# Raw five-engine conditioned attention: moving the conditioning-token projections for the last two head groups into the opening row-maxima phase, and ordering the first score tiles after them

A Trainium2 kernel in raw Bass, reviewed for correctness before it was run.

## The reference

~~~python
import numpy as np
import jax
import jax.numpy as jnp
def _softmax(x, axis=-1):
    return jax.nn.softmax(x, axis=axis)
def _gelu(x):
    return jax.nn.gelu(x, approximate=True)
def _silu(x):
    return jax.nn.silu(x)
def _sigmoid(x):
    return jax.nn.sigmoid(x)
def _layernorm(x, axis=-1, eps=1e-05):
    m = jnp.mean(x, axis=axis, keepdims=True)
    v = jnp.var(x, axis=axis, keepdims=True)
    return (x - m) / jnp.sqrt(v + eps)
def _scatter_add(tgt, idx, src, axis=0):
    return tgt.at[idx].add(src)
def _segment_sum(src, seg, n):
    return jax.ops.segment_sum(src, seg, n)
kernel_name = 'mk_cond_resid_d1_seqx_r2_6301cc'
def setup_inputs(seed: int=0):
    np.random.seed(seed)
    _w = jnp.asarray
    def _rec_inputs():
        import jax
        import jax.numpy as jnp
        _rk = jax.random.key(seed)
        x = -0.0002928 + 1 * jax.random.normal(jax.random.fold_in(_rk, 1), (8, 512, 512), jnp.float32)
        _lenS = 512 - jax.random.randint(jax.random.fold_in(_rk, 7), (8,), 0, max(1, 512 // 4) + 1, jnp.int32)
        _lenS2 = 512 - jax.random.randint(jax.random.fold_in(_rk, 8), (8,), 0, max(1, 512 // 4) + 1, jnp.int32)
        cond_1024 = 0.0061147 + 1.02565 * jax.random.normal(jax.random.fold_in(_rk, 11), (8, 512), jnp.float32)
        return (x, cond_1024)
    x, cond_1024 = _rec_inputs()
    def _L0_cond_setup():
        import jax, jax.numpy as jnp
        import numpy as np
        D_MODEL = 512
        NUM_HEADS = 16
        HEAD_DIM = D_MODEL // NUM_HEADS
        def _split_heads(t):
            B, S, _ = t.shape
            return t.reshape(B, S, NUM_HEADS, HEAD_DIM).transpose(0, 2, 1, 3)
        key = jax.random.key(seed)
        ks = jax.random.split(key, 8)
        B, S = (4, 512)
        scale = 1.0 / np.sqrt(D_MODEL)
        return {'x': jax.random.normal(ks[0], (B, S, D_MODEL), jnp.float32), 'tokens': jax.random.normal(ks[1], (B, 1, D_MODEL), jnp.float32), 'Wq': jax.random.normal(ks[2], (D_MODEL, D_MODEL), jnp.float32) * scale, 'bq': jnp.zeros((D_MODEL,), jnp.float32), 'Wk': jax.random.normal(ks[3], (D_MODEL, D_MODEL), jnp.float32) * scale, 'bk': jnp.zeros((D_MODEL,), jnp.float32), 'Wv': jax.random.normal(ks[4], (D_MODEL, D_MODEL), jnp.float32) * scale, 'bv': jnp.zeros((D_MODEL,), jnp.float32)}
    _L0_cond_all = _L0_cond_setup()
    _L0_cond_in = {k: v for k, v in _L0_cond_all.items() if k in ('Wq', 'bq', 'Wk', 'bk', 'Wv', 'bv')}
    del _L0_cond_all
    return {'x': x, 'cond_1024': cond_1024, 'L0_cond_Wq': _L0_cond_in['Wq'], 'L0_cond_bq': _L0_cond_in['bq'], 'L0_cond_Wk': _L0_cond_in['Wk'], 'L0_cond_bk': _L0_cond_in['bk'], 'L0_cond_Wv': _L0_cond_in['Wv'], 'L0_cond_bv': _L0_cond_in['bv']}
def reference(x, cond_1024, L0_cond_Wq, L0_cond_bq, L0_cond_Wk, L0_cond_bk, L0_cond_Wv, L0_cond_bv):
    import jax
    import jax.numpy as jnp
    def _L0_cond_ref(x, tokens, Wq, bq, Wk, bk, Wv, bv):
        import jax, jax.numpy as jnp
        import numpy as np
        D_MODEL = 512
        NUM_HEADS = 16
        HEAD_DIM = D_MODEL // NUM_HEADS
        def _split_heads(t):
            B, S, _ = t.shape
            return t.reshape(B, S, NUM_HEADS, HEAD_DIM).transpose(0, 2, 1, 3)
        Q = _split_heads(x @ Wq.T + bq)
        K = _split_heads(x @ Wk.T + bk)
        V = _split_heads(x @ Wv.T + bv)
        tQ = _split_heads(tokens @ Wq.T + bq)
        tK = _split_heads(tokens @ Wk.T + bk)
        cQ = Q + tQ
        cK = K + tK
        scores = jnp.einsum('bhqd,bhkd->bhqk', cQ, cK) / jnp.sqrt(jnp.float32(HEAD_DIM))
        attn = jax.nn.softmax(scores, axis=-1)
        out = jnp.einsum('bhqk,bhkd->bhqd', attn, V)
        B, H, S, hd = out.shape
        return out.transpose(0, 2, 1, 3).reshape(B, S, D_MODEL)
    x = x + _L0_cond_ref(x, cond_1024[:, None, :], L0_cond_Wq, L0_cond_bq, L0_cond_Wk, L0_cond_bk, L0_cond_Wv, L0_cond_bv)
    return x
_drawn_inputs = setup_inputs
def setup_inputs(seed=0):
    import zlib
    import numpy as np
    out = dict(_drawn_inputs(seed))
    spreads = {'L0_cond_bq': (0.0, 0.38), 'L0_cond_bk': (0.0, 0.8), 'L0_cond_bv': (0.0, 0.1)}
    factors = {}
    for name, (base, spread) in spreads.items():
        noise = np.random.default_rng([zlib.crc32(name.encode()), seed]).standard_normal(out[name].shape)
        drawn = base * np.exp(spread * noise) if base else spread * noise
        out[name] = jnp.asarray(drawn.astype(out[name].dtype))
    for name, factor in factors.items():
        out[name] = (out[name] * factor).astype(out[name].dtype)
    return out
~~~

## The kernel before

This version failed with a data race:

~~~text
PsumBankConflict: PSUM bank conflict (core 0): DVE READ(bank2) and the earlier PE WRITE(bank2) both use PSUM bank 2, partitions 0-31, and nothing orders them: the earlier instruction is PE instruction #228 and engine DVE is only synchronized with PE instructions through #215. Two engines may not access one 2048-byte PSUM bank within the same 32-partition quadrant at the same time, reads included and whether or not their bytes overlap (here partitions 0-127 on PE and 0-127 on DVE): the bank is one single-ported RAM per partition and the hardware does not arbitrate. On trn2 the NEFF runs to completion and NRT reports TRAINIUM_NC_ERROR_TYPE_PSUM_COLLISION (NRT_EXEC_COMPLETED_WITH_ERR, code 1004), a colliding read can return corrupted data and a colliding Activation or DVE write is mostly dropped; measured for every pairing of a PE write, an Activation read or write and a DVE read or write in one block, clean across quadrants and across banks. Order the two with a semaphore wait, or put them on different banks. (neuron-cc's scheduler fences such pairs, in a pass concourse does not run; Tile serializes the accesses to each PSUM bank.)
Prior Instruction I-418 :  PE Matmult wait:S[p_ks]>=1 out=[dt.float32@bank2_set:[[512, 128], [1, 512]]] in=[dt.float32r@Qs_set:[[6144, 98], [1, 512]], dt.float32r@Ks_set:[[6144, 98], [1, 128]]] start_tensor_calc=True stop_tensor_calc=True tile_size=(128, 128) tile_position=(0, 0)  update:S[t_st]++1
[cut]
~~~

~~~python
from contextlib import ExitStack
import concourse.bass as bass
from concourse import mybir
F32 = mybir.dt.float32
F32R = mybir.dt.float32r
ALU = mybir.AluOpType
ACT = mybir.ActivationFunctionType
AXX = mybir.AxisListType.X
P = 128
B, S, D = 8, 512, 512
H, HD = 16, 32
KC = D // P
G = B * KC
NSLOT = 3
NB = 3
SLOTS = 16
SCALE = float(HD) ** -0.5
FIN = 5
MAX_LEAD = 7
PROJ = (3, 3, 3, 3, 2, 0, 3, 3, 3, 3, 3, 3, 0, 1, 2, 1)
LATE_VALUES, EARLY_VALUES = 5, 12
TURN_AT = 11
V_AT, X_AT, Q_HI_AT, K_HI_AT = 4, 5, 10, 17
Q_LO_AT, K_LO_AT = 12, 18
FINISH_AT = (6, 6, 7, 8, 9)
def cond_attention(nc, xT, condT, wqT, wkT, wvT, biasT, outT):
    with ExitStack() as ctx:
        def sb(name, shape, dt=F32):
            return ctx.enter_context(nc.sbuf_tensor(name, shape, dt))
        def sem(name):
            return ctx.enter_context(nc.semaphore(name))
        Qs = sb("Qs", [P, NSLOT, 4, S], F32R)
        Ks = sb("Ks", [P, NSLOT, 4, S], F32R)
        Pt = sb("Pt", [P, KC, 4, S])
        A = sb("A", [P, 4, S])
        Wh = sb("Wh", [P, 3, KC, D], F32R)
        Wl = sb("Wl", [P, 3, KC, D], F32R)
        Xh = sb("Xh", [P, 2, KC, S], F32R)
        Xl = sb("Xl", [P, 2, KC, S], F32R)
        V = sb("V", [P, 2, KC, D])
        xr = sb("xr", [P, 2, S])
        hi = sb("hi", [P, 2, S], F32R)
        lo = sb("lo", [P, 2, S], F32R)
        res = sb("res", [P, S])
        rr = sb("rr", [P, S])
        ot = sb("ot", [P, S])
        rc = sb("rc", [P, 16])
        mf = sb("mf", [P, 2, 16])
        mx = sb("mx", [P, 2, 32], F32R)
        mt = sb("mt", [P, 2, 32])
        ones = sb("ones", [P, HD])
        cT = sb("cT", [P, KC, B])
        Ch = sb("Ch", [P, KC, B], F32R)
        Cl = sb("Cl", [P, KC, B], F32R)
        bqk = sb("bqk", [P, 3, KC])
        b2 = sb("b2", [P, 2, KC])
        tb = sb("tb", [P, 2, KC, B])
        bank = [ctx.enter_context(nc.psum_tensor(f"bank{i}", [P, 512], F32)) for i in range(8)]
        MXB = bank[0:2]
        STB = bank[2:4]
        OB = bank[4]
        RB = bank[5:8]
        d_c = sem("d_c")
        d_w = [[sem(f"d_w{i}{kc}") for kc in range(KC)] for i in range(3)]
        d_x0 = [sem(f"d_x0{kc}") for kc in range(KC)]
        d_x = [sem(f"d_x{i}") for i in range(2)]
        d_st = [[sem(f"d_st{i}{qk}") for qk in range(2)] for i in range(NSLOT)]
        d_mr = [sem(f"d_mr{i}") for i in range(2)]
        d_res = sem("d_res")
        d_out = sem("d_out")
        p_ks = sem("p_ks")
        p_w = sem("p_w")
        p_x = sem("p_x")
        p_mh = sem("p_mh")
        p_ml = sem("p_ml")
        p_a = sem("p_a")
        a_c = sem("a_c")
        a_w = sem("a_w")
        a_wv = sem("a_wv")
        a_x = sem("a_x")
        a_hi = sem("a_hi")
        a_v = sem("a_v")
        a_e = sem("a_e")
        v_c = sem("v_c")
        v_cl = sem("v_cl")
        v_b2 = sem("v_b2")
        v_tb = sem("v_tb")
        v_w = sem("v_w")
        v_x = sem("v_x")
        v_lo = sem("v_lo")
        v_mx = sem("v_mx")
        v_mt = sem("v_mt")
        v_f = sem("v_f")
        v_a = sem("v_a")
        t_tb = sem("t_tb")
        t_pj = sem("t_pj")
        t_vj = sem("t_vj")
        t_mx = sem("t_mx")
        t_st = sem("t_st")
        t_pv = sem("t_pv")
        t_l = sem("t_l")
        t_last = sem("t_last")
        wdram = [wqT, wkT, wvT]
        wraw = [Pt[:, i, :, :] for i in range(3)]
        xraw = Pt[:, 3, :, :]
        turns = {}
        def ring_bank(use):
            return RB[turns[use] % NB]
        def freed(use):
            kind, g = use
            return {"q": (v_lo, 2 * g + 1), "k": (v_lo, 2 * g + 2), "v": (a_v, g + 1),
                    "sum": (v_f, FIN * g + 1)}[kind]
        def st_unit(g, kc, j):
            return SLOTS * g + 4 * kc + j + 1
        def finished(g, i):
            return FIN * g + i
        def due(t, n, at, ahead, first=0):
            g = t - at // SLOTS + ahead
            return g if n == at % SLOTS and first <= g < G else None
        def tensor_program(e):
            order = []
            def take(use):
                turns[use] = len(order)
                order.append(use)
                if len(order) > NB:
                    e.wait_ge(*freed(order[-1 - NB]))
                return ring_bank(use)
            def x_wait(b, kc):
                if b == 0:
                    e.wait_ge(v_x, kc + 1)
                else:
                    e.wait_ge(p_x, KC * (b - 1) + kc + 1)
            def project_qk(qk, g, n):
                b, c = divmod(g, KC)
                kc, i = divmod(n, 3)
                use = ("qk"[qk], g)
                if n == 0:
                    take(use)
                if b == 0:
                    weights_wait(qk, c)
                if c == 0 and qk == 0 and i == 0:
                    x_wait(b, kc)
                w, x = ((Wh, Xh), (Wh, Xl), (Wl, Xh))[i]
                m = e.matmul(ring_bank(use)[:, :], w[:, qk, c, kc * P:(kc + 1) * P], x[:, b % 2, kc, :],
                             start=(n == 0), stop=(n == 11))
                if n == 11:
                    m.then_inc(t_pj, 1)
            def weights_wait(qk, c):
                if c < 2:
                    e.wait_ge(v_w, 2 * c + qk + 1)
                else:
                    e.wait_ge(p_w, KC + 2 * (c - 2) + qk + 1)
            def condition(qk, c, n):
                kc, i = divmod(n, 3)
                if n == 0:
                    e.wait_ge(v_cl, 1)
                    weights_wait(qk, c)
                    if c >= 1:
                        e.wait_ge(v_tb, 2 * (c - 1) + qk + 1)
                w, x = ((Wh, Ch), (Wh, Cl), (Wl, Ch))[i]
                m = e.matmul(STB[qk][:, c * B:(c + 1) * B], w[:, qk, c, kc * P:(kc + 1) * P], x[:, kc, :],
                             start=(n == 0), stop=(n == 11))
                if n == 11:
                    m.then_inc(t_tb, 1)
            def project_v(g, n):
                b, c = divmod(g, KC)
                kc, i = divmod(n, 3)
                use = ("v", g)
                if n == 0:
                    take(use)
                if i == 0 and g == 0:
                    e.wait_ge(p_w, kc + 1)
                if i == 0 and c == 0:
                    x_wait(b, kc)
                x, w = ((Xh, Wh), (Xl, Wh), (Xh, Wl))[i]
                m = e.matmul(ring_bank(use)[:, :], x[:, b % 2, kc, c * P:(c + 1) * P], w[:, 2, kc, :],
                             start=(n == 0), stop=(n == 11))
                if n == 11:
                    m.then_inc(t_vj, 1)
            def project(kind, g, n):
                if kind == "v":
                    project_v(g, n)
                else:
                    project_qk("qk".index(kind), g, n)
            def maxima(u):
                g, m = divmod(u, SLOTS)
                qc, j = divmod(m, 4)
                sl = g % NSLOT
                if u >= 2:
                    e.wait_ge(v_mx, u - 1)
                if m == 0:
                    e.wait_ge(d_st[sl][0], 16 * 3 * (g // NSLOT + 1))
                    e.wait_ge(d_st[sl][1], 16 * 3 * (g // NSLOT + 1))
                e.matmul(MXB[u % 2][:, :], Qs[0:96, sl, j, qc * P:(qc + 1) * P], Ks[0:96, sl, j, :],
                         start=True, stop=True).then_inc(t_mx, 1)
            def scores(g, n):
                kc, j = divmod(n, 4)
                sl = g % NSLOT
                if n == 0:
                    e.wait_ge(d_mr[g % 2], 64 * (g // 2 + 1))
                    if g < NSLOT:
                        e.wait_ge(p_ks, g + 1)
                u = SLOTS * g + n
                if u >= 2:
                    e.wait_ge(a_e, u - 1)
                e.matmul(STB[u % 2][:, :], Ks[0:98, sl, j, kc * P:(kc + 1) * P], Qs[0:98, sl, j, :],
                         start=True, stop=True).then_inc(t_st, 1)
            def values(g, kc):
                b, c = divmod(g, KC)
                if kc == 0 and g >= 1:
                    e.wait_ge(v_f, finished(g - 1, FIN))
                if c == 0:
                    e.wait_ge(a_v, KC * b + kc + 1)
                e.wait_ge(a_e, st_unit(g, kc, 3))
                for j in range(4):
                    h = 4 * c + j
                    m = e.matmul(OB[32 * j:32 * j + 32, :], V[:, b % 2, kc, h * HD:(h + 1) * HD],
                                 Pt[:, kc, j, :], start=(kc == 0), stop=(kc == KC - 1))
                m.then_inc(t_pv, 1)
            def sums(g):
                bk = take(("sum", g))
                e.wait_ge(p_a, 3 * (g + 1))
                for j in range(4):
                    m = e.matmul(bk[32 * j:32 * j + 32, :], ones[:, :], A[:, j, :], start=True, stop=True)
                m.then_inc(t_l, 1)
            def last_values(kc):
                if kc == 0:
                    e.wait_ge(v_mx, SLOTS * G)
                e.wait_ge(a_e, st_unit(G - 1, kc, 3))
                for j in range(4):
                    h = H - 4 + j
                    m = e.matmul(MXB[0][32 * j:32 * j + 32, :], V[:, (B - 1) % 2, kc, h * HD:(h + 1) * HD],
                                 Pt[:, kc, j, :], start=(kc == 0), stop=(kc == KC - 1))
                if kc == KC - 1:
                    m.then_inc(t_last, 1)
            def last_sums():
                e.wait_ge(v_a, 2)
                for j in range(4):
                    e.matmul(MXB[1][32 * j:32 * j + 32, :], ones[:, :], A[:, j, :], start=True, stop=False)
                e.wait_ge(a_e, st_unit(G - 1, KC - 1, 3))
                for j in range(4):
                    m = e.matmul(MXB[1][32 * j:32 * j + 32, :], ones[:, :], Pt[:, KC - 1, j, :],
                                 start=False, stop=True)
                m.then_inc(t_last, 1)
            for g in (0, 1):
                for qk in (0, 1):
                    for n in range(12):
                        project_qk(qk, g, n)
                        condition(qk, g, n)
            first = [(k, g, n) for k, g in (("v", 0), ("v", 1), ("v", 2), ("q", 2), ("k", 2)) for n in range(12)]
            done = 0
            for u in range(SLOTS + MAX_LEAD):
                maxima(u)
                more = 2 if u < SLOTS else 3
                for k, g, n in first[done:done + more]:
                    project(k, g, n)
                    if k != "v":
                        condition("qk".index(k), g, n)
                done += more
            for k, g, n in first[done:]:
                project(k, g, n)
                condition("qk".index(k), g, n)
            for qk in (0, 1):
                for n in range(12):
                    condition(qk, 3, n)
            for t in range(G):
                work = [(k, t + 3, n) for k in "vqk" if t + 3 < G for n in range(12)]
                done = 0
                for n in range(SLOTS):
                    scores(t, n)
                    u = SLOTS * (t + 1) + n + MAX_LEAD
                    if u < SLOTS * G:
                        maxima(u)
                    for k, g, i in work[done:done + PROJ[n]]:
                        project(k, g, i)
                    done += PROJ[n]
                    if n == LATE_VALUES and t >= 1:
                        values(t - 1, 2)
                        values(t - 1, 3)
                        sums(t - 1)
                    if n == EARLY_VALUES:
                        for kc in (0, 1):
                            if t < G - 1:
                                values(t, kc)
                            else:
                                last_values(kc)
            last_values(2)
            last_sums()
            last_values(3)
        def scalar_program(e):
            def w_hi(qk, c):
                e.wait_ge(d_w[qk][c], 16)
                e.activation(Wh[:, qk, c, :], wraw[qk][:, c, :], ACT.Copy).then_inc(a_w, 1)
            def wv_hi(kc):
                e.wait_ge(d_w[2][kc], 16)
                e.activation(Wh[:, 2, kc, :], wraw[2][:, kc, :], ACT.Copy).then_inc(a_wv, 1)
            def x0_hi(kc):
                e.wait_ge(d_x0[kc], 16)
                e.activation(Xh[:, 0, kc, :], xraw[:, kc, :], ACT.Copy).then_inc(a_x, 1)
            def x_hi(b, kc):
                n = KC * (b - 1) + kc
                e.wait_ge(d_x[n % 2], 16 * (n // 2 + 1))
                if b >= 2 and kc == 0:
                    e.wait_ge(t_pj, 2 * KC * (b - 1))
                    e.wait_ge(t_vj, KC * (b - 1))
                e.activation(Xh[:, b % 2, kc, :], xr[:, n % 2, :], ACT.Copy).then_inc(a_x, 1)
            def qk_hi(qk, g):
                b, c = divmod(g, KC)
                e.wait_ge(t_pj, 2 * g + qk + 1)
                if b == 0:
                    e.wait_ge(v_tb, 2 * c + qk + 1)
                if g >= 1:
                    e.wait_ge(d_st[(g - 1) % NSLOT][qk], 16 * 3 * ((g - 1) // NSLOT + 1))
                e.activation(hi[:, qk, :], ring_bank(("qk"[qk], g))[:, :], ACT.Identity,
                             bias=tb[:, qk, c, b:b + 1]).then_inc(a_hi, 1)
            def v_copy(g):
                b, c = divmod(g, KC)
                e.wait_ge(t_vj, g + 1)
                if b >= 2 and c == 0:
                    e.wait_ge(t_pv, KC * KC * (b - 1))
                e.activation(V[:, b % 2, c, :], ring_bank(("v", g))[:, :], ACT.Copy).then_inc(a_v, 1)
            def exps(g, n):
                kc, j = divmod(n, 4)
                u = SLOTS * g + n
                if j == 0 and g >= 1:
                    e.wait_ge(t_pv, KC * (g - 1) + kc + 1)
                    e.wait_ge(p_a, 3 * (g - 1) + max(kc, 1))
                e.wait_ge(t_st, u + 1)
                e.activation(Pt[:, kc, j, :], STB[u % 2][:, :], ACT.Exp, scale=SCALE).then_inc(a_e, 1)
            e.wait_ge(d_c, 32)
            e.activation(Ch[:, :, :], cT[:, :, :], ACT.Copy).then_inc(a_c, 1)
            x0_hi(0)
            w_hi(0, 0)
            for kc in range(1, KC):
                x0_hi(kc)
            w_hi(1, 0)
            w_hi(0, 1)
            w_hi(1, 1)
            qk_hi(0, 0)
            wv_hi(0)
            wv_hi(1)
            qk_hi(1, 0)
            wv_hi(2)
            wv_hi(3)
            qk_hi(0, 1)
            for c in (2, 3):
                w_hi(0, c)
                w_hi(1, c)
            qk_hi(1, 1)
            x_hi(1, 0)
            x_hi(1, 1)
            for g in range(3):
                v_copy(g)
            x_hi(1, 2)
            qk_hi(0, 2)
            qk_hi(1, 2)
            for t in range(G):
                for n in range(SLOTS):
                    exps(t, n)
                    if (g := due(t, n, V_AT, 3, 3)) is not None:
                        v_copy(g)
                    if (g := due(t, n, X_AT, 3, 3)) is not None and g + KC < G:
                        x_hi(g // KC + 1, g % KC)
                    if (g := due(t, n, Q_HI_AT, 3, 3)) is not None:
                        qk_hi(0, g)
                    if (g := due(t, n, K_HI_AT, 3, 3)) is not None:
                        qk_hi(1, g)
        def vector_program(e):
            def w_lo(qk, c):
                e.wait_ge(a_w, 2 * c + qk + 1)
                e.tensor_tensor(Wl[:, qk, c, :], wraw[qk][:, c, :], Wh[:, qk, c, :].bitcast(F32),
                                ALU.subtract).then_inc(v_w, 1)
            def x0_lo(kc):
                e.wait_ge(a_x, kc + 1)
                e.tensor_tensor(Xl[:, 0, kc, :], xraw[:, kc, :], Xh[:, 0, kc, :].bitcast(F32),
                                ALU.subtract).then_inc(v_x, 1)
            def bias(qk, c):
                e.wait_ge(t_tb, 2 * c + qk + 1)
                if c == 0 and qk == 0:
                    e.wait_ge(v_b2, 1)
                e.tensor_tensor(tb[:, qk, c, :], STB[qk][:, c * B:(c + 1) * B],
                                b2[:, qk, c:c + 1].to_broadcast([P, B]), ALU.add).then_inc(v_tb, 1)
            def qk_lo(qk, g):
                b, c = divmod(g, KC)
                e.wait_ge(a_hi, 2 * g + qk + 1)
                if g >= 1:
                    e.wait_ge(d_st[(g - 1) % NSLOT][qk], 16 * 3 * ((g - 1) // NSLOT + 1))
                e.scalar_tensor_tensor(lo[:, qk, :], ring_bank(("qk"[qk], g))[:, :], tb[:, qk, c, b:b + 1],
                                       hi[:, qk, :].bitcast(F32), ALU.add, ALU.subtract).then_inc(v_lo, 1)
            def row_maxima(u):
                g, m = divmod(u, SLOTS)
                qc, j = divmod(m, 4)
                if m == 0 and g >= 2:
                    e.wait_ge(p_ml, g - 1)
                e.wait_ge(t_mx, u + 1)
                e.reduce_max(mf[:, g % 2, 4 * j + qc:4 * j + qc + 1], MXB[u % 2][:, :], AXX).then_inc(v_mx, 1)
            def maxima_turned(g):
                e.wait_ge(p_ml, g + 1)
                if g >= 2:
                    e.wait_ge(d_mr[g % 2], 64 * (g // 2))
                e.transpose(mt[:, g % 2, :], mx[:, g % 2, :].bitcast(F32)).then_inc(v_mt, 1)
            def sums_turned(g):
                if g < G - 1:
                    e.wait_ge(t_l, g + 1)
                else:
                    e.wait_ge(t_last, 1)
                if g >= 1:
                    e.wait_ge(v_f, finished(g - 1, FIN))
                bk = ring_bank(("sum", g)) if g < G - 1 else MXB[1]
                e.transpose(rr[:, :], bk[:, :]).then_inc(v_f, 1)
            def sums_inverted(g):
                e.wait_ge(v_f, finished(g, 1))
                e.reciprocal(rc[:, :], rr[:, :].rearrange("p (n i) -> p n i", i=32)[:, :, 0]).then_inc(v_f, 1)
            def inverse_turned(g):
                e.wait_ge(v_f, finished(g, 2))
                e.transpose(rr[:, :].rearrange("p (n i) -> p n i", i=32),
                            rc[:, :].unsqueeze(2).to_broadcast([P, 16, 32])).then_inc(v_f, 1)
            def normalised(g):
                O = OB if g < G - 1 else MXB[0]
                e.wait_ge(v_f, finished(g, 3))
                if g < G - 1:
                    e.wait_ge(t_pv, KC * (g + 1))
                else:
                    e.wait_ge(t_last, 2)
                e.tensor_tensor(O[:, :], O[:, :], rr[:, :], ALU.mult).then_inc(v_f, 1)
            def added(g):
                O = OB if g < G - 1 else MXB[0]
                c = g % KC
                e.wait_ge(v_f, finished(g, 4))
                e.wait_ge(d_res, 16 * (g + 1))
                if g >= 1:
                    e.wait_ge(d_out, 16 * g)
                e.scalar_tensor_tensor(ot[:, :], O[:, :], bqk[:, 2, c:c + 1], res[:, :],
                                       ALU.add, ALU.add).then_inc(v_f, 1)
            def last_adds(kc):
                if kc == 1:
                    e.wait_ge(t_l, G - 1)
                e.wait_ge(a_e, st_unit(G - 1, kc, 3))
                if kc == 2:
                    e.wait_ge(v_a, 1)
                e.tensor_tensor(A[:, :, :], Pt[:, 0, :, :] if kc == 1 else A[:, :, :], Pt[:, kc, :, :],
                                ALU.add).then_inc(v_a, 1)
            e.memset(ones[:, :], 1.0).then_inc(v_c, 1)
            e.wait_ge(d_c, 32)
            e.tensor_tensor(b2[:, :, :], bqk[:, 0:2, :], bqk[:, 0:2, :], ALU.add).then_inc(v_b2, 1)
            e.wait_ge(a_c, 1)
            e.tensor_tensor(Cl[:, :, :], cT[:, :, :], Ch[:, :, :].bitcast(F32), ALU.subtract).then_inc(v_cl, 1)
            x0_lo(0)
            w_lo(0, 0)
            for kc in range(1, KC):
                x0_lo(kc)
            w_lo(1, 0)
            w_lo(0, 1)
            w_lo(1, 1)
            for g in (0, 1):
                for qk in (0, 1):
                    bias(qk, g)
                    qk_lo(qk, g)
            for u in range(SLOTS + MAX_LEAD):
                row_maxima(u)
                if u == SLOTS + 3:
                    maxima_turned(0)
            for qk in (0, 1):
                bias(qk, 2)
                qk_lo(qk, 2)
            for qk in (0, 1):
                bias(qk, 3)
            for t in range(G):
                for n in range(SLOTS):
                    u = SLOTS * (t + 1) + n + MAX_LEAD
                    if u < SLOTS * G:
                        row_maxima(u)
                    if (g := due(t, n, TURN_AT, 1, 1)) is not None:
                        maxima_turned(g)
                    if (g := due(t, n, FINISH_AT[0], -1)) is not None:
                        sums_turned(g)
                    if (g := due(t, n, FINISH_AT[1], -1)) is not None:
                        sums_inverted(g)
                    if (g := due(t, n, FINISH_AT[2], -1)) is not None:
                        inverse_turned(g)
                    if (g := due(t, n, FINISH_AT[3], -1)) is not None:
                        normalised(g)
                    if (g := due(t, n, FINISH_AT[4], -1)) is not None:
                        added(g)
                    if (g := due(t, n, Q_LO_AT, 3, 3)) is not None:
                        qk_lo(0, g)
                    if (g := due(t, n, K_LO_AT, 3, 3)) is not None:
                        qk_lo(1, g)
                    if t == G - 1 and n in (FINISH_AT[4], 15):
                        last_adds(1 if n < 15 else 2)
            sums_turned(G - 1)
            sums_inverted(G - 1)
            inverse_turned(G - 1)
            normalised(G - 1)
            added(G - 1)
        def pool_program(e):
            def x_lo(b, kc):
                n = KC * (b - 1) + kc
                e.wait_ge(a_x, KC + n + 1)
                e.tensor_tensor(Xl[:, b % 2, kc, :], xr[:, n % 2, :], Xh[:, b % 2, kc, :].bitcast(F32),
                                ALU.subtract).then_inc(p_x, 1)
            def parts(g):
                e.wait_ge(v_mx, SLOTS * (g + 1))
                if g >= 2:
                    e.wait_ge(v_mt, g - 1)
                e.tensor_copy(mx[:, g % 2, 0:16], mf[:, g % 2, :]).then_inc(p_mh, 1)
                e.wait_ge(p_mh, g + 1)
                e.tensor_tensor(mx[:, g % 2, 16:32], mf[:, g % 2, :], mx[:, g % 2, 0:16].bitcast(F32),
                                ALU.subtract).then_inc(p_ml, 1)
            def add(g, kc):
                if kc == 1 and g >= 1:
                    e.wait_ge(t_l, g)
                if kc > 1:
                    e.wait_ge(p_a, 3 * g + kc - 1)
                e.wait_ge(a_e, st_unit(g, kc, 3))
                e.tensor_tensor(A[:, :, :], Pt[:, 0, :, :] if kc == 1 else A[:, :, :], Pt[:, kc, :, :],
                                ALU.add).then_inc(p_a, 1)
            for sl in range(NSLOT):
                e.memset(Ks[96:98, sl, :, :].bitcast(F32), -1.0).then_inc(p_ks, 1)
            e.wait_ge(p_ks, NSLOT)
            for kc in range(KC):
                e.wait_ge(a_wv, kc + 1)
                e.tensor_tensor(Wl[:, 2, kc, :], wraw[2][:, kc, :], Wh[:, 2, kc, :].bitcast(F32),
                                ALU.subtract).then_inc(p_w, 1)
            for c in (2, 3):
                for qk in (0, 1):
                    e.wait_ge(a_w, 2 * c + qk + 1)
                    e.tensor_tensor(Wl[:, qk, c, :], wraw[qk][:, c, :], Wh[:, qk, c, :].bitcast(F32),
                                    ALU.subtract).then_inc(p_w, 1)
            x_lo(1, 0)
            x_lo(1, 1)
            parts(0)
            x_lo(1, 2)
            for t in range(G):
                if t >= 1:
                    add(t - 1, 3)
                b, kc = divmod(t + 3, KC)
                if b + 1 < B:
                    x_lo(b + 1, kc)
                if t < G - 1:
                    add(t, 1)
                    if t + 1 < G:
                        parts(t + 1)
                    add(t, 2)
        def sync_program(e):
            def w(i, n):
                e.dma_start(wraw[i][:, n, :], wdram[i][n]).then_inc(d_w[i][n], 16)
            def load_x0(kc):
                e.dma_start(xraw[:, kc, :], xT[0, kc * P:(kc + 1) * P, :]).then_inc(d_x0[kc], 16)
            def stack(qk, g):
                sl = g % NSLOT
                dst = (Qs, Ks)[qk]
                if g >= NSLOT and qk == 0:
                    e.wait_ge(t_st, SLOTS * (g - NSLOT + 1))
                e.wait_ge(a_hi, 2 * g + qk + 1)
                for r in ((0, 1), (0, 2))[qk]:
                    e.dma_start(dst[r:96:3, sl, :, :].bitcast(F32),
                                hi[:, qk, :].bitcast(F32)).then_inc(d_st[sl][qk], 16)
                e.wait_ge(v_lo, 2 * g + qk + 1)
                r = (2, 1)[qk]
                e.dma_start(dst[r:96:3, sl, :, :].bitcast(F32),
                            lo[:, qk, :].bitcast(F32)).then_inc(d_st[sl][qk], 16)
            def maxima_rows(g):
                if g >= NSLOT:
                    e.wait_ge(t_st, SLOTS * (g - NSLOT + 1))
                e.wait_ge(v_mt, g + 1)
                rows = Qs[96:98, g % NSLOT, :, :].rearrange("h j (q a i) -> h (j q) a i", a=4, i=32)
                for a in range(4):
                    e.dma_start(rows[:, :, a, :].bitcast(F32),
                                mt[32 * a:32 * a + 32, g % 2, :]).then_inc(d_mr[g % 2], 16)
            def load_x(b, kc):
                n = KC * (b - 1) + kc
                if n >= 2:
                    e.wait_ge(p_x, n - 1)
                e.dma_start(xr[:, n % 2, :], xT[b, kc * P:(kc + 1) * P, :]).then_inc(d_x[n % 2], 16)
            def load_res(g):
                b, c = divmod(g, KC)
                if g >= 1:
                    e.wait_ge(v_f, finished(g - 1, FIN))
                e.dma_start(res[:, :], xT[b, c * P:(c + 1) * P, :]).then_inc(d_res, 16)
            def store(g):
                b, c = divmod(g, KC)
                e.wait_ge(v_f, finished(g, FIN))
                e.dma_start(outT[b, c * P:(c + 1) * P, :], ot[:, :]).then_inc(d_out, 16)
            e.dma_start(cT[:, :, :], condT).then_inc(d_c, 16)
            e.dma_start(bqk[:, :, :], biasT).then_inc(d_c, 16)
            load_x0(0)
            w(0, 0)
            for kc in range(1, KC):
                load_x0(kc)
            for i, n in ((1, 0), (0, 1), (1, 1), (2, 0), (2, 1), (2, 2), (2, 3)):
                w(i, n)
            stack(0, 0)
            for c in (2, 3):
                w(0, c)
                w(1, c)
            stack(1, 0)
            load_x(1, 0)
            load_x(1, 1)
            stack(0, 1)
            stack(1, 1)
            load_x(1, 2)
            maxima_rows(0)
            stack(0, 2)
            stack(1, 2)
            for t in range(G):
                b, kc = divmod(t + 3, KC)
                if b + 1 < B:
                    load_x(b + 1, kc)
                if t >= 1 and t + 2 < G:
                    stack(0, t + 2)
                    stack(1, t + 2)
                if t >= 1:
                    load_res(t - 1)
                    store(t - 1)
                if t + 1 < G:
                    maxima_rows(t + 1)
            load_res(G - 1)
            store(G - 1)
            e.wait_ge(d_out, 16 * G)
        block = ctx.enter_context(nc.Block())
        @block.tensor
        def _(e):
            tensor_program(e)
        @block.scalar
        def _(e):
            scalar_program(e)
        @block.vector
        def _(e):
            vector_program(e)
        @block.gpsimd
        def _(e):
            pool_program(e)
        @block.sync
        def _(e):
            sync_program(e)
def kernel(x, cond_1024, L0_cond_Wq, L0_cond_bq, L0_cond_Wk, L0_cond_bk, L0_cond_Wv, L0_cond_bv):
    import numpy as np
    import concourse.bacc as bacc
    from concourse.bass_utils import run_bass_kernel_spmd
    def rows(a):
        return np.ascontiguousarray(np.asarray(a))
    def heads_inner(a):
        a = np.asarray(a)
        return a.reshape(KC, 4, HD, -1).transpose(0, 2, 1, 3).reshape(a.shape)
    def chunks(a):
        return a.reshape(KC, P, KC, P).transpose(2, 1, 0, 3).reshape(KC, P, D)
    biases = [heads_inner(L0_cond_bq), heads_inner(L0_cond_bk), np.asarray(L0_cond_bv)]
    arrays = {
        "xT": rows(np.asarray(x).transpose(0, 2, 1)),
        "condT": rows(np.asarray(cond_1024).T.reshape(KC, P, B).transpose(1, 0, 2)),
        "wqT": rows(chunks(heads_inner(L0_cond_Wq).T)),
        "wkT": rows(chunks(heads_inner(L0_cond_Wk).T)),
        "wvT": rows(np.asarray(L0_cond_Wv).T.reshape(KC, P, D)),
        "biasT": rows(np.stack([np.asarray(v).reshape(KC, P).T for v in biases], axis=1)),
    }
    nc = bacc.Bacc("TRN2", target_bir_lowering=False, num_devices=1)
    args = [nc.dram_tensor(n, a.shape, mybir.dt.from_np(a.dtype), kind="ExternalInput").ap()
            for n, a in arrays.items()]
    out = nc.dram_tensor("outT", (B, D, S), F32, kind="ExternalOutput").ap()
    cond_attention(nc, *args, out)
    r = run_bass_kernel_spmd(nc, [arrays], core_ids=[0])
    return np.ascontiguousarray(r.results[0]["outT"].transpose(0, 2, 1))
~~~

## The change

The score banks `STB` also hold the small conditioning-token projections during start-up, and the first score matmuls must not overwrite a bank that the Vector engine is still reading. The change computes the projections of groups 2 and 3 in one block after the first seventeen maxima. It folds them into the bias table inside the Vector engine's maxima loop, one unit later. The first two `scores` matmuls then wait on `v_tb` for the last bias read of their own bank, so each bank is handed over from conditioning to scores in order.

~~~diff
--- before.py
+++ after.py
@@ -202,8 +202,10 @@
                         e.wait_ge(p_ks, g + 1)
                 u = SLOTS * g + n
                 if u >= 2:
                     e.wait_ge(a_e, u - 1)
+                else:
+                    e.wait_ge(v_tb, 2 * KC - 1 + u)
                 e.matmul(STB[u % 2][:, :], Ks[0:98, sl, j, kc * P:(kc + 1) * P], Qs[0:98, sl, j, :],
                          start=True, stop=True).then_inc(t_st, 1)
             def values(g, kc):
                 b, c = divmod(g, KC)
@@ -250,20 +252,19 @@
             first = [(k, g, n) for k, g in (("v", 0), ("v", 1), ("v", 2), ("q", 2), ("k", 2)) for n in range(12)]
             done = 0
             for u in range(SLOTS + MAX_LEAD):
                 maxima(u)
+                if u == SLOTS:
+                    for c in (2, 3):
+                        for qk in (0, 1):
+                            for n in range(12):
+                                condition(qk, c, n)
                 more = 2 if u < SLOTS else 3
                 for k, g, n in first[done:done + more]:
                     project(k, g, n)
-                    if k != "v":
-                        condition("qk".index(k), g, n)
                 done += more
             for k, g, n in first[done:]:
                 project(k, g, n)
-                condition("qk".index(k), g, n)
-            for qk in (0, 1):
-                for n in range(12):
-                    condition(qk, 3, n)
             for t in range(G):
                 work = [(k, t + 3, n) for k in "vqk" if t + 3 < G for n in range(12)]
                 done = 0
                 for n in range(SLOTS):
@@ -457,15 +458,16 @@
                     bias(qk, g)
                     qk_lo(qk, g)
             for u in range(SLOTS + MAX_LEAD):
                 row_maxima(u)
+                if u == SLOTS + 1:
+                    for c in (2, 3):
+                        for qk in (0, 1):
+                            bias(qk, c)
                 if u == SLOTS + 3:
                     maxima_turned(0)
             for qk in (0, 1):
-                bias(qk, 2)
                 qk_lo(qk, 2)
-            for qk in (0, 1):
-                bias(qk, 3)
             for t in range(G):
                 for n in range(SLOTS):
                     u = SLOTS * (t + 1) + n + MAX_LEAD
                     if u < SLOTS * G:
~~~

## The check

The check is the build for the chip, then a run in the instruction-level simulator with its race detector on. The run must end, and the outputs must be finite and agree with the reference within bounds. The ways it can end:

A. it passes
B. a data race: two accesses to the same memory (SBUF, PSUM or DRAM) that nothing orders, a PSUM bank conflict among them
C. a semaphore race: a wait that different increments can meet, or an increment or clear that is not ordered with a wait and can change what the wait sees
D. deadlock or hang: instructions wait on each other for ever, whether the build finds the cycle, the simulator stops, or the run times out
E. NaN or inf turns up in an output or on the way
F. wrong values: finite, but they differ from the reference by more than the check allows
G. a read of memory that was never written or still holds another tile's data, or an access out of bounds
H. the build refuses the kernel: no space, an operand or instruction that the hardware rules do not allow, or a check of the builder such as low-precision accumulation
I. the chip stops the program with an error

## The review, before the run

**Bank handover to scores (the reported conflict).** `bias` is the only writer of `v_tb`, in the order (0,0), (1,0), (0,1), (1,1), (0,2), (1,2), (0,3), (1,3). The last read of `STB[0]` brings it to 7 and the last read of `STB[1]` to 8. The new `e.wait_ge(v_tb, 2 * KC - 1 + u)` asks for 7 at u=0 and 8 at u=1. From u=2 on, `a_e` orders bank reuse. The PSUM page of the Trainium skill says two engines may not be in one bank and quadrant together; this wait closes the old pair.

**Conditioning groups among themselves.** `condition(qk, c, 0)` waits `v_tb >= 2 * (c - 1) + qk + 1`, so each group starts only after the previous group in its bank has been read. `t_tb` increments follow the order in which `bias` waits for them, so those counts agree.

**Program order around the moved block (least trust).** Tensor side, in `for u in range(SLOTS + MAX_LEAD)`: after `maxima(16)`, which brings `t_mx` to 17, `if u == SLOTS` issues all four groups (0,2), (1,2), (0,3), (1,3). Only then can the loop reach `maxima(17)`. The waits are:
- (0,2) needs `v_tb >= 3` and (1,2) needs 4. Both are met by the four biases of the `for g in (0, 1)` loop, which leave `v_tb` at 4.
- (0,3) needs `2 * (3 - 1) + 0 + 1 = 5`, which is the increment of `bias(0, 2)`.

Vector side: `bias(0, 2)` sits under `if u == SLOTS + 1`, after `row_maxima(17)`. That call executes `e.wait_ge(t_mx, u + 1)`, which is `t_mx >= 18`. The eighteenth increment comes from `maxima(17)`.

The cycle is therefore:
- PE stands at `condition(0, 3, 0)` on `v_tb >= 5`.
- DVE stands at `row_maxima(17)` on `t_mx >= 18`, and `bias(0, 2)` is behind it.
- `maxima(17)` is behind PE's wait.

No other instruction increments `v_tb` or `t_mx`, and each engine takes its stream in order, so nothing can break it. The previous text interleaved group 2 with later projections and put group 3 after the whole maxima loop. `bias(0, 2)` came after DVE's last `row_maxima` of the opening loop, whose maxima PE had already issued, so that order had no such cycle. A block of only c=2 at this point would also be safe; the c=3 groups need a bias that DVE defers by one unit.

**Whether something else fails first.** PE work up to `maxima(16)` is the same as in the earlier version, which ran through this region to the first scores. By then `first` has advanced 32 items, all of kind "v", so removing the interleaved `condition` calls changes nothing earlier.
- `maxima(16)` needs both `d_st[1]` at 48, three DMAs of 16 each, which `stack(0,1)` and `stack(1,1)` supply.
- `p_w` reaches 5 to 8 from Pool in the order `weights_wait` assumes; Pool does not wait on the blocked engines there.
- `condition(0,2)` and `condition(1,2)` write banks 2 and 3 with no reader active.
- The other engines then drain: ACT stops in `v_copy(2)` on `t_vj >= 3`, since only 8 of its 12 matmuls are issued. No new unordered access appears.

**Buffers, shapes and numerics.** Operands, slices, dtypes and the three-term hi/lo products are unchanged. `tb` for groups 2 and 3 would still be written before `qk_lo` and before the `qk_hi` wait on `v_tb`. `start=(n == 0)` clears a bank only when its earlier group is complete. None of this is reached after the stall.

Chances: A 2%, B 2%, C 1%, D 93%, E 0%, F 1%, G 0%, H 1%, I 0%.

Forecast: D.

## The result

The version deadlocked.

~~~text
DeadlockException: Deadlock detected!
simulate(): machine quiescent with 47 timeline(s) still parked — deadlock:
  core 0 I-323: parked on DeviceAcquire { device: Engine { engine: PE, component: WAIT_STAGE }, role: OTHER, parts: DeviceParts { mask: 65535, mode: 0 } }
  core 0 I-323: parked on SemWait { wait: SyncWait { sync_type: semaphore, id: 145, ant_name: Some("v_tb"), wait_mode: sem_ge_imm, wait_value: Some(5), wait_reg: None }, receive_overhead_ns: 29 }
  core 0 I-324: parked on DeviceAcquire { device: Engine { engine: PE, component: WAIT_STAGE }, role: OTHER, parts: DeviceParts { mask: 65535, mode: 0 } }
  core 0 I-325: parked on DeviceAcquire { device: Engine { engine: PE, component: WAIT_STAGE }, role: OTHER, parts: DeviceParts { mask: 65535, mode: 0 } }
  core 0 I-326: parked on DeviceAcquire { device: Engine { engine: PE, component: WAIT_STAGE }, role: OTHER, parts: DeviceParts { mask: 65535, mode: 0 } }
  core 0 I-327: parked on DeviceAcquire { device: Engine { engine: PE, component: WAIT_STAGE }, role: OTHER, parts: DeviceParts { mask: 65535, mode: 0 } }
  core 0 I-328: parked on DeviceAcquire { device: Engine { engine: PE, component: WAIT_STAGE }, role: OTHER, parts: DeviceParts { mask: 65535, mode: 0 } }
  core 0 I-329: parked on DeviceAcquire { device: Engine { engine: PE, component: WAIT_STAGE }, role: OTHER, parts: DeviceParts { mask: 65535, mode: 0 } }
  core 0 I-330: parked on DeviceAcquire { device: Engine { engine: PE, component: WAIT_STAGE }, role: OTHER, parts: DeviceParts { mask: 65535, mode: 0 } }
  core 0 I-4682: parked on SemWait { wait: SyncWait { sync_type: semaphore, id: 155, ant_name: Some("t_vj"), wait_mode: sem_ge_imm, wait_value: Some(3), wait_reg: None }, receive_overhead_ns: 8 }
  core 0 I-4684: parked on DeviceAcquire { device: Engine { engine: Activation, component: WAIT_STAGE }, role: OTHER, parts: DeviceParts { mask: 65535, mode: 0 } }
  core 0 I-4687: parked on DeviceAcquire { device: Engine { engine: Activation, component: WAIT_STAGE }, role: OTHER, parts: DeviceParts { mask: 65535, mode: 0 } }
  core 0 I-6344: parked on SemWait { wait: SyncWait { sync_type: semaphore, id: 156, ant_name: Some("t_mx"), wait_mode: sem_ge_imm, wait_value: Some(18)
~~~

## The repair

A later version passed the same check. Against the failing version:

~~~diff
--- before.py
+++ after.py
@@ -459,7 +459,7 @@
                     qk_lo(qk, g)
             for u in range(SLOTS + MAX_LEAD):
                 row_maxima(u)
-                if u == SLOTS + 1:
+                if u == SLOTS:
                     for c in (2, 3):
                         for qk in (0, 1):
                             bias(qk, c)
~~~

## Why

The fault is a cycle between the tensor and vector streams, made by where the two new blocks sit in their loops.

**Tensor stream, in code order.** In the trip u = 16 of `for u in range(SLOTS + MAX_LEAD)`, `maxima(16)` comes first and brings `t_mx` to 17. The new `if u == SLOTS` block follows with the conditioning groups, written here as (qk, c): (0,2), (1,2), (0,3), (1,3). `maxima(17)` comes only in the next trip.

The first matmul of a group waits with `e.wait_ge(v_tb, 2 * (c - 1) + qk + 1)`. Groups (0,2) and (1,2) ask for 3 and 4, which the four opening `bias` calls supply. Group (0,3) asks for 2·2 + 0 + 1 = 5. The fifth increment belongs to `bias(0, 2)`.

**Vector stream, in code order.** In trip u = 16 it runs `row_maxima(16)`. In trip u = 17 it runs `row_maxima(17)`, whose `e.wait_ge(t_mx, u + 1)` asks for 18. Only after that does `if u == SLOTS + 1` reach `bias(0, 2)`.

**The cycle.** The eighteenth increment of `t_mx` comes from `maxima(17)`, which stands behind the wait for `v_tb` 5. The fifth increment of `v_tb` comes from `bias(0, 2)`, which stands behind the wait for `t_mx` 18. Only `maxima` calls increment `t_mx` and only `bias` calls increment `v_tb`, and every later call of either kind stands behind these two.

**The tool's report.** It shows these values. I-323, beside PE entries, is parked on `v_tb` with `wait_value: Some(5)`. On PE only group (0,3) asks for that value. I-6344 is parked on `t_mx` with `wait_value: Some(18)`, which only `row_maxima(17)` asks for.

I-4682, on `t_vj` with value 3, is `v_copy(2)` on Activation and is a consequence. By the end of trip u = 15 PE has issued 32 items of `first`, which finishes v(0) and v(1) and leaves v(2) at 8 of 12 matmuls.

**The repair.** It is one line: `if u == SLOTS + 1:` becomes `if u == SLOTS:` on the vector side. The biases now follow `row_maxima(16)`, which needs `t_mx` 17, and `maxima(16)` supplies that before PE enters the block. The streams then alternate:
- `bias(0, 2)` takes `t_tb` 5 from group (0,2) and releases group (0,3).
- `bias(1, 2)` takes `t_tb` 6 and releases group (1,3), which asks for `v_tb` 6.
- `bias(0, 3)` and `bias(1, 3)` take 7 and 8.

Each wait in this exchange now has a producer that does not stand behind it, so this is a cure. No wait was loosened or dropped, and the repaired version passed.

**The earlier race.** In the version before, `bias(0, 3)` read `STB[0]`, bank 2, after `condition(0, 3)`. The first score matmul writes the same bank and waited on nothing from that read. Counting matmuls only, `condition(0, 3)` ends at #215 and `scores(0, 0)` is #228, as that report says. The change answered it with the `v_tb` waits of 7 and 8 in `scores`, and these lines have no part in the deadlock.

**Not settled.** The evidence does not show whether the repaired version still needs those waits. There `maxima(19)` already waits for `v_mx` 18, and `row_maxima(17)`, which supplies it, follows all four biases in the vector stream. A version without the waits was not run. The deadlock report is cut off, so most of the 47 parked timelines cannot be read.

## On a chip

Yes, the kernel would hang on a chip too. Both waits are real semaphore waits in the code, and the Trainium skill's page "Debugging Trainium Hangs" lists an unsatisfiable set of semaphore waits among the causes of a hang, which ends in an execute timeout. The TensorE page says matmuls stay in program order and only weight loads are pulled ahead, so `maxima(17)` could not overtake; no chip run is shown.

## The review in hindsight

The review was right and named the exact cycle. What decided it was placing both new blocks within their loop trips. PE reaches group (0,3) before `maxima(17)`, while on the vector side "That call executes `e.wait_ge(t_mx, u + 1)`, which is `t_mx >= 18`", with `bias(0, 2)` behind it. The run reported both wait values, 5 on `v_tb` and 18 on `t_mx`, and also the predicted side effect, Activation parked on `t_vj` at 3.

Two further steps made the forecast firm. The review checked that the waits for groups (0,2) and (1,2) are met, so PE does get as far as (0,3). It also checked that `p_w` and `d_st[1]` do not stall PE earlier.

Its remark that a block of only c=2 at this point would be safe follows from the counts of the c=2 groups, but it also depends on where the c=3 groups and their biases then go, and it was not run. No real flaw in the argument shows.

## What to carry to other kernels

When matching work is moved into the loops of two in-order engines, write both streams out around the new place and check that each wait's producer stands before the other engine's blocked wait. An offset of one trip between the two sides is enough to close a cycle if the first side needs an answer in the middle of its block. Check each item of the block separately: here the first two groups needed nothing new, and the third needed a result that the other engine held back by one trip. A wait added to cure a race must be read together with every instruction that was moved along with it.
